# A change to a kernel

A Trainium2 kernel in raw Bass. Each change is traced through the code before it is run; then its result is given, and at the end why.

## The inputs

From the reference program:

~~~python
kernel_name = 'mk_adaln_ffn_d2_seqx_r8_c5d1bc'
~~~

The reference program's inputs, by name, type and shape:

~~~text
x: float32 [64, 32, 512]
cond_128: float32 [64, 128]
fside_S_0: float32 [32]
L0_cond_W0: float32 [128, 128]
L0_cond_b0: float32 [128]
L0_cond_W1: float32 [128, 128]
L0_cond_b1: float32 [128]
L0_cond_W2: float32 [128, 8]
L0_cond_b2: float32 [8]
L0_cond_weight: float32 [8, 32, 32, 1]
L0_cond_bias_k: float32 [8, 32]
L0_ffn_gate_w: float32 [8, 512]
L0_ffn_base_w: float32 [512, 512]
L0_ffn_base_b: float32 [512]
L0_ffn_lora_A: float32 [8, 16, 512]
L0_ffn_lora_B: float32 [8, 512, 16]
L1_cond_weight: float32 [32, 8, 9]
L1_cond_c_weight: float32 [32, 128]
L1_ffn_router_w: float32 [4, 512]
L1_ffn_A: float32 [4, 16, 512]
L1_ffn_B: float32 [4, 512, 16]
~~~

## The kernel

This version passes the check below. Parts that the changes do not touch are left out, as marked.

~~~python
from contextlib import ExitStack
import concourse.bass as bass
from concourse import mybir
F32 = mybir.dt.float32
F32R = mybir.dt.float32r
ALU = mybir.AluOpType
ACT = mybir.ActivationFunctionType
AX_X = mybir.AxisListType.X
P = 128
G = 4
TG = 4
C = 32
BT = P // C
D = 512
DC = D // P
NB = 64
TT = G * TG
TOK = TG * P
K0 = 8
# ... lines 20 to 24 left out
LG = ER0 + E0
WX = LG + D
HX = LG + P
PJ = ER1 + E1
QE, QO = 5, 4
NE, NO = QE * PJ, QO * PJ
TAPS = QE + QO
# ... lines 32 to 34 left out
A_COND, A_W0, A_W1, A_W2, A_B0, A_B1, A_B2, A_MB, A_N = 0, 64, 192, 320, 328, 329, 330, 338, 466
S_CTX, S_FS, S_BB, S_N = 0, 128, 129, 133
def two_layer_mixer(nc: bass.Bass, xT, early, wrep, lgw, wT, wrow, lbT, az, tapw, b1T, side, out):
    with ExitStack() as ctx:
        def sb(name, shape, dt=F32):
            return ctx.enter_context(nc.sbuf_tensor(name, shape, dt))
        def sem(name):
            return ctx.enter_context(nc.semaphore(name))
# ... lines 43 to 48 left out
        early_s = sb("early_s", [P, A_N])
        wrep_s = sb("wrep_s", [P, C, K0])
        side_s = sb("side_s", [P, S_N])
        lgw_s = sb("lgw_s", [P, DC, LG])
        x1T = sb("x1T", [P, 2, DC, TOK])
        x1_flat = x1T[:, :, :, :].rearrange("p a c n -> p a (c n)")
        wT_s = x1_flat[:, 0, :].rearrange("p (c o) -> p c o", c=DC)
        az_s = x1_flat[:, 1, 0:4 * NE].rearrange("p (m h e) -> p m h e", m=2, h=2)
        lbT_s = x1_flat[:, 1, 4 * NE:4 * NE + D]
        outb = sb("outb", [P, DC, TOK])
        out_flat = outb[:, :, :].rearrange("p c n -> p (c n)")
        tapw_s = out_flat[:, 0:TAPS * P]
        b1T_s = out_flat[:, TAPS * P:TAPS * P + D]
# ... lines 62 to 64 left out
        ue = s_sb
# ... lines 66 to 69 left out
        agg = late[:, 0:TT * C].rearrange("p (t o) -> p t o", o=C)
# ... lines 71 to 80 left out
        place_r = sb("place_r", [NB, BT, C])
        attT = sb("attT", [K0, NB])
        mixT = sb("mixT", [P, TT, BT, C])
        mixbias = sb("mixbias", [P, TT])
        ctxbias = sb("ctxbias", [P, TT])
        lg_sum = sb("lg_sum", [P, LG])
        pj_sum = sb("pj_sum", [P, PJ])
        sum_w = sb("sum_w", [P, DC])
        row_b = sb("row_b", [KB, TOK], F32R)
        xw_h = sb("xw_h", [P, DC, WX], F32R)
        xw_l = sb("xw_l", [P, DC, WX], F32R)
        base_h, base_l = xw_h[:, :, LG:WX], xw_l[:, :, LG:WX]
        lb_h = sb("lb_h", [P, D], F32R)
        lb_l = sb("lb_l", [P, D], F32R)
        sw_h = sb("sw_h", [P, 2, NE], F32R)
        sw_l = sb("sw_l", [P, 2, NE], F32R)
        uw_h = sb("uw_h", [P, 2, NE], F32R)
        uw_l = sb("uw_l", [P, 2, NE], F32R)
        vw_h = sb("vw_h", [P, 2, NO], F32R)
        vw_l = sb("vw_l", [P, 2, NO], F32R)
        tap_h = sb("tap_h", [P, TAPS, P], F32R)
        tap_l = sb("tap_l", [P, TAPS, P], F32R)
        b1_h = sb("b1_h", [P, D], F32R)
# ... lines 104 to 108 left out
        lgs, p0 = xp[:, :, 0:LG], xp[:, :, LG:WX]
        lw = sb("lw", [P, TG, ER0])
        lwTh = sb("lwTh", [P, TOK], F32R)
        lwTl = sb("lwTl", [P, TOK], F32R)
        x1Th = sb("x1Th", [P, DC, TOK], F32R)
        x1Tl = sb("x1Tl", [P, DC, TOK], F32R)
        xs = sb("xs", [P, 2, 2, P])
        xs_flat = xs[:, :, :, :].rearrange("p a h n -> p (a h n)")
        obc = xs_flat[0:K0, :].rearrange("k (b o) -> k b o", o=C)
        xsh = sb("xsh", [P, 2, TOK], F32R)
# ... lines 119 to 129 stand in the diff
            return (xTh, xTl) if g else (x1Th, x1Tl)
        def x1_parts(i):
            return (x1Th, x1Tl) if i < G - 1 else (xTh, xTl)
        def sum_parts(i):
            return (xsh, xsl) if i < G - 1 else (xw_h[:, 0:2, 0:TOK], xw_l[:, 0:2, 0:TOK])
        xs_last = xT_s[:, 0, 0:2, :]
        above = sb("above", [P, TG * E0 * 2 * E0])
        eq = sb("eq", [P, TG * E0 * E0])
        prod_half = above[:, 0:TG // 2 * C * K0].rearrange("p (t o k) -> p t o k", t=TG // 2, o=C)
# ... lines 139 to 147 left out
        ps = ctx.enter_context(nc.psum_tensor("ps", [P, 8, 512], F32))
        Y = (0, 1, 0, 1)
        DLT = (0, 1, 2, 3)
        DLT_LAST = ((4, 0, 0, TOK), (5, 1, 0, TOK), (0, 2, 0, TOK), (1, 3, 0, TOK // 2), (6, 3, TOK // 2, TOK))
        XLG = (0, 1)
        LGM = (6, 0)
        P0 = (2, 3, 4, 5)
        LWT, PJB, MWT = 6, 7, 7
        RING = (2, 3, 4, 5)
        HID, ATT, LGS = 7, 6, 1
# ... lines 158 to 164 stand in the diff
            return RING[(3 * t + "SUV".index(k)) % len(RING)]
        def cols(t):
            return slice(t * P, (t + 1) * P)
        def lg_cols(t):
            return slice(t % 2 * LG, (t % 2 + 1) * LG)
        consts, const_step, ident_ok, out_act, place_step, place_ok, warm_ok, zero_ok = (
            sem(n) for n in ("consts", "const_step", "ident_ok", "out_act", "place_step", "place_ok", "warm_ok", "zero_ok"))
        in_early, in_wrep, in_lgw, in_side, in_lb, in_az, in_tap, in_b1 = (
            sem(f"in_{n}") for n in ("early", "wrep", "lgw", "side", "lb", "az", "tap", "b1"))
        in_base = [sem(f"in_base{c}") for c in range(DC)]
        in_wrow = [sem(f"in_wrow{c}") for c in range(DC)]
        xT_in = [[sem(f"xT_in{a}{c}") for c in range(DC)] for a in range(2)]
# ... lines 177 to 184 stand in the diff
                             "tap_hi", "tap_lo", "b1_hi", "b1_lo"))
        lgt_ok, lgsum_mm, lgsum_ok, azt_ok, wsum_ok, brow_mm, xb_ok, ctx_mm, ctx_ok, pjsum_mm, pjsum_ok, pj_ctx_ok = (
            sem(n) for n in ("lgt_ok", "lgsum_mm", "lgsum_ok", "azt_ok", "wsum_ok", "brow_mm", "xb_ok", "ctx_mm", "ctx_ok",
                             "pjsum_mm", "pjsum_ok", "pj_ctx_ok"))
        x_hi, x_lo, xl_mm, xl_ok, xa_mm, xa_ok, p0_mm, p0_ok, lg_mm, lg_ok, lgw_hi, lgw_lo = (
            sem(n) for n in ("x_hi", "x_lo", "xl_mm", "xl_ok", "xa_mm", "xa_ok", "p0_mm", "p0_ok", "lg_mm", "lg_ok",
                             "lgw_hi", "lgw_lo"))
        gate0_step, dif0_ok, ex0_ok, lw_ok, lwT_mm, lwT_hi, lwT_lo = (
            sem(n) for n in ("gate0_step", "dif0_ok", "ex0_ok", "lw_ok", "lwT_mm", "lwT_hi", "lwT_lo"))
        y_mm, x1_ok, x1_hi, x1_lo, xs_ok, xs_hi, xs_lo = (
            sem(n) for n in ("y_mm", "x1_ok", "x1_hi", "x1_lo", "xs_ok", "xs_hi", "xs_lo"))
        s_mm, u_mm, v_mm, s_ok, ze_ok, zo_ok, ze_hi, zo_hi, ze_lo, zo_lo, z_last = (
            sem(n) for n in ("s_mm", "u_mm", "v_mm", "s_ok", "ze_ok", "zo_ok", "ze_hi", "zo_hi", "ze_lo", "zo_lo", "z_last"))
# ... lines 198 to 204 stand in the diff
            if where is ps:
                return ps[rows, MWT, 0:TG // 2 * P].rearrange("p (q n) -> p q n", n=P)
            return mwT[rows, :].rearrange("p (q a n) -> p q a n", a=2, n=P)[:, :, a, :]
        def x1_part(i, n):
            hi, lo = x1_parts(i)
            if i < G - 1:
                return x1T[:, i % 2, :, cols(n)], hi[:, :, cols(n)], lo[:, :, cols(n)]
# ... lines 212 to 218 left out
        block = ctx.enter_context(nc.Block())
        @block.sync
        def _(sp):
            def load_xT(g, c):
                sp.dma_start(xT_s[:, g % 2, c, :], xT[g, :, c, :]).then_inc(xT_in[g % 2][c], 16)
            sp.dma_start(early_s[:, :], early).then_inc(in_early, 16)
            sp.dma_start(lgw_s[:, :, :], lgw).then_inc(in_lgw, 16)
# ... lines 226 to 239 stand in the diff
                if g + 2 < G:
                    for c in range(DC):
                        sp.wait_ge(x1_ok, DC * g + c + 1)
                        load_xT(g + 2, c)
                if g:
                    for c in range(DC):
                        sp.wait_ge(out_ok, DC * (g - 1) + c + 1)
                        sp.dma_start(out[g - 1, :, c, :], outb[:, c, :]).then_inc(out_done[c], 16)
            for n, (bank, c, first, end) in enumerate(DLT_LAST):
                if n % 2 == 0:
                    sp.wait_ge(out_ok, DC * (G - 1) + n // 2 + 1)
                    sp.dma_start(out[G - 1, :, c, first:end], outb[:, c, first:end]).then_inc(out_done[c], 16)
            for c in range(DC):
                sp.wait_ge(out_done[c], 16 * (G if c < DC - 1 else G + 1))
        @block.gpsimd
        def _(pool):
# ... lines 256 to 268 left out
            def bias_rows(g):
                if g == 1:
                    pool.wait_ge(obc_lo, 1)
                elif g:
                    pool.wait_ge(xs_lo, TG * g)
                b0 = g * TG * BT
                nc.gpsimd.tensor_tensor(obc, attT[:, b0:b0 + TG * BT].unsqueeze(2).to_broadcast([K0, TG * BT, C]),
                                        early_s[0:K0, A_MB:A_MB + C].unsqueeze(1).to_broadcast([K0, TG * BT, C]),
                                        ALU.mult).then_inc(obc_ok, 1)
            def context(g):
                nc.gpsimd.tensor_tensor(pj_ctx[:, :, :], pj_sum[:, :].unsqueeze(1).to_broadcast([P, TG, PJ]),
                                        ctxbias[:, TG * g:TG * (g + 1)].unsqueeze(2).to_broadcast([P, TG, PJ]),
                                        ALU.mult).then_inc(pj_ctx_ok, 1)
            def x_low(g, c):
                pool.wait_ge(x_hi, DC * g + c + 1)
                hi, lo = x_parts(g)
                nc.gpsimd.tensor_tensor(lo[:, c, :], xT_s[:, g % 2, c, :], hi[:, c, :].bitcast(F32),
                                        ALU.subtract).then_inc(x_lo, 1)
            def z_low(p, t):
                pool.wait_ge(ze_hi, TG * p + t + 1)
                nc.gpsimd.tensor_tensor(zl[:, t, 0:QE, :].rearrange("p k e -> p (k e)"), zf[:, t % 2, 0:NE],
                                        zh[:, t, 0:QE, :].bitcast(F32).rearrange("p k e -> p (k e)"),
                                        ALU.subtract).then_inc(ze_lo, 1)
                pool.wait_ge(zo_hi, TG * p + t + 1)
                nc.gpsimd.tensor_tensor(zl[:, t, QE:TAPS, :].rearrange("p k e -> p (k e)"), zf[:, t % 2, NE:NE + NO],
                                        zh[:, t, QE:TAPS, :].bitcast(F32).rearrange("p k e -> p (k e)"),
                                        ALU.subtract).then_inc(zo_lo, 1)
            def x1_low(i, n):
                pool.wait_ge(x1_hi, TG * i + n + 1)
                full, hi, lo = x1_part(i, n)
                nc.gpsimd.tensor_tensor(lo, full, hi.bitcast(F32), ALU.subtract).then_inc(x1_lo, 1)
            def shifted_low(n, lo, full, hi):
                pool.wait_ge(suv_hi, n)
                nc.gpsimd.tensor_tensor(lo, full, hi.bitcast(F32), ALU.subtract).then_inc(suv_lo, 1)
            pool.wait_ge(in_lgw, 16)
            nc.gpsimd.tensor_tensor(lgw_t[:, 0:2, :], lgw_s[:, 0:2, :], lgw_s[:, 2:4, :], ALU.add).then_inc(const_step, 1)
            pool.wait_ge(const_step, 3)
            nc.gpsimd.tensor_tensor(lgw_t[:, 2, :], lgw_t[:, 0, :], lgw_t[:, 1, :], ALU.add).then_inc(lgt_ok, 1)
# ... lines 307 to 340 stand in the diff
                    for c in range(DC):
                        x_low(n, c)
                    if i == 1:
                        pool.wait_ge(ctx_ok, 1)
                        pool.wait_ge(pjsum_ok, 1)
                        pool.wait_ge(mix_ok, BT * G)
                        context(0)
                    for t in range(TG):
                        z_low(p, t)
                        x1_low(i, t)
                    bias_rows(n)
                else:
                    for c in range(DC):
                        x1_low(i, c)
# ... lines 355 to 365 left out
        def _(act):
            act.dma_start(wrep_s[:, :, :], wrep).then_inc(in_wrep, 16)
            act.wait_ge(warm_ok, 1)
            nc.scalar.activation(warm[:, :], warm[:, :], ACT.Gelu)
            def x_high(g, c):
                act.wait_ge(xT_in[g % 2][c], 16 * (g // 2 + 1))
                if g > 1 and c == 0:
                    act.wait_ge(p0_mm, TG * g)
                nc.scalar.activation(x_parts(g)[0][:, c, :], xT_s[:, g % 2, c, :], ACT.Copy).then_inc(x_hi, 1)
            def xl_out(half):
                act.wait_ge(xl_mm, half + 1)
                nc.scalar.activation(lgs[:, 2 * half:2 * half + 2, :],
                                     ps[:, XLG[half], 0:2 * LG].rearrange("p (t e) -> p t e", e=LG),
                                     ACT.Copy).then_inc(xl_ok, 1)
            def xa_out(g, t):
                act.wait_ge(xa_mm, TG * (g - 1) + t + 1)
                if t == 0:
                    act.wait_ge(lw_ok, g)
                    act.wait_ge(y_mm, DC * (g - 1) + 1)
                nc.scalar.activation(xp[:, t, 0:HX], ps[:, P0[t], 0:HX], ACT.Copy).then_inc(xa_ok, 1)
            def p0_out(g, t):
                act.wait_ge(p0_mm, TG * g + t + 1)
                if g == 0:
                    if t == 0:
                        act.wait_ge(agg_ok, 1)
                    nc.scalar.activation(p0[:, t, :], ps[:, P0[t], :], ACT.Copy).then_inc(p0_ok, 1)
                else:
                    nc.scalar.activation(xp[:, t, HX:WX], ps[:, P0[t], 0:WX - HX], ACT.Copy).then_inc(p0_ok, 1)
            def s_out(p, t):
# ... lines 395 to 397 left out
                nc.scalar.activation(s_sb[:, t % 2, :], ps[:, ring(t, "S"), 0:NE], ACT.Copy).then_inc(s_ok, 1)
            def z_high(p, t):
# ... lines 400 to 402 left out
                nc.scalar.activation(zh[:, t, 0:QE, :].rearrange("p k e -> p (k e)"), zf[:, t % 2, 0:NE],
                                     ACT.Copy).then_inc(ze_hi, 1)
                act.wait_ge(zo_ok, TG * p + t + 1)
                nc.scalar.activation(zh[:, t, QE:TAPS, :].rearrange("p k e -> p (k e)"), zf[:, t % 2, NE:NE + NO],
                                     ACT.Copy).then_inc(zo_hi, 1)
            def gate_exp(i, g, dif_ok, ex_ok):
                act.wait_ge(dif_ok, i + 1)
                nc.scalar.activation(g["ex"][:, :, :], g["dif"][:, :, :], ACT.Exp).then_inc(ex_ok, 1)
            def lwT_high(i):
                act.wait_ge(lwT_mm, i + 1)
                nc.scalar.activation(lwTh[:, :], ps[:, LWT, :], ACT.Copy).then_inc(lwT_hi, 1)
            def x1_high(i, n):
# ... lines 415 to 422 left out
                nc.scalar.activation(hi, full, ACT.Copy).then_inc(x1_hi, 1)
            def sums_high(i, n):
                act.wait_ge(xs_ok, TG * i + n + 1)
                even, odd, full, hi, lo = sum_part(i, n)
                nc.scalar.activation(hi, full, ACT.Copy).then_inc(xs_hi, 1)
            def mwT_high(p):
                act.wait_ge(mwT_mm, p + 1)
                for a in range(2):
                    nc.scalar.activation(mw_half(mwT, 0, a), mw_half(ps, a, a), ACT.Copy).then_inc(mwT_hi, 1)
            def bias_high(g):
                act.wait_ge(obc_ok, g + 1)
                if g:
# ... lines 435 to 441 stand in the diff
                                         ACT.Copy).then_inc(mix_ok, 1)
            def base_high(c):
                act.wait_ge(in_base[c], 16)
                nc.scalar.activation(base_h[:, c, :], wT_s[:, c, :], ACT.Copy).then_inc(base_hi, 1)
            act.wait_ge(in_early, 16)
# ... lines 447 to 452 stand in the diff
            act.wait_ge(att_max, 1)
            nc.scalar.activation(att_e[:, :], ps[0:NB, ATT, 0:K0], ACT.Exp, bias=att_m[:, :],
                                 accum_out=att_s[:, :]).then_inc(att_exp, 1)
            x_high(0, 0)
            base_high(0)
            act.wait_ge(attT_mm, 1)
            nc.scalar.activation(attT[:, :], attT_b, ACT.Copy).then_inc(attT_ok, 1)
# ... lines 460 to 506 stand in the diff
            p0_out(1, 0)
            p0_out(1, 1)
            sums_high(0, 0)
            sums_high(0, 1)
            p0_out(1, 2)
            lwT_high(1)
            p0_out(1, 3)
            sums_high(0, 2)
            sums_high(0, 3)
            for i in range(1, G - 1):
                p, n = i - 1, i + 1
                for c in range(DC):
                    x_high(n, c)
# ... lines 520 to 533 left out
                p0_out(n, 0)
                mwT_high(p)
                gate_exp(n, gate0, dif0_ok, ex0_ok)
                p0_out(n, 1)
                p0_out(n, 2)
                lwT_high(n)
                p0_out(n, 3)
            act.wait_ge(consts, 2)
            nc.scalar.activation(ident_r[:, :], ident[:, :], ACT.Copy).then_inc(ident_ok, 1)
# ... lines 543 to 567 left out
            for n, (bank, c, first, end) in enumerate(DLT_LAST):
                if n % 2:
                    act.wait_ge(d_mm, DC * p + n + 1)
                    act.wait_ge(out_done[c], 16 * p)
                    nc.scalar.activation(outb[:, c, first:end], ps[:, bank, 0:end - first], ACT.Copy).then_inc(out_act, 1)
                    act.wait_ge(out_act, n // 2 + 1)
                    act.dma_start(out[G - 1, :, c, first:end], outb[:, c, first:end]).then_inc(out_done[c], 16)
        @block.vector
        def _(dve):
            GATE_STEPS = 7
            def gates(i, g, logits, e, scale, step_sem, dif_ok, ex_ok):
# ... lines 579 to 604 left out
            def minus(lo, full, hi):
                return nc.vector.tensor_tensor(lo, full, hi.bitcast(F32), ALU.subtract)
            def mix_sum(step, prod, t0, n):
                nc.vector.tensor_tensor(prod, attb[:, t0:t0 + n, :].unsqueeze(2).to_broadcast([P, n, C, K0]),
                                        wrep_s[:, :, :].unsqueeze(1).to_broadcast([P, n, C, K0]),
                                        ALU.mult).then_inc(prod_ok, 1)
                dve.wait_ge(prod_ok, step)
                nc.vector.reduce_sum(agg[:, t0:t0 + n, :], prod, AX_X).then_inc(agg_ok, 1)
            def mix_half(g, half):
                step = MIX_STEPS[g - 1] + half + 1
                dve.wait_ge(agg_ok, step - 1)
                mix_sum(step, prod_half, TG * g + half * TG // 2, TG // 2)
# ... lines 617 to 632 left out
            def lwT_low(i):
                dve.wait_ge(lwT_hi, i + 1)
                minus(lwTl[:, :], ps[:, LWT, :], lwTh[:, :]).then_inc(lwT_lo, 1)
            def bias_low(g):
                dve.wait_ge(obc_hi, g + 1)
                minus(row_b[32:32 + K0, :], xs_flat[0:K0, :], row_b[0:K0, :]).then_inc(obc_lo, 1)
            def bias_x(i, c):
# ... lines 640 to 642 left out
                if i == 0:
                    dve.wait_ge(xl_mm, 2)
                    dve.wait_ge(wsum_ok, DC)
                nc.vector.scalar_tensor_tensor(out=xT_s[:, i % 2, c, :], in0=ps[:, BROW[i], :], scalar=sum_w[:, c:c + 1],
                                               in1=xT_s[:, i % 2, c, :], op0=ALU.mult, op1=ALU.add).then_inc(xb_ok, 1)
            def make_x1(i, c):
                dve.wait_ge(y_mm, DC * i + c + 1)
                dve.wait_ge(xb_ok, DC * i + c + 1)
                nc.vector.scalar_tensor_tensor(out=x1T[:, i % 2, c, :], in0=ps[:, Y[c], :],
                                               scalar=side_s[:, S_BB + c:S_BB + c + 1], in1=xT_s[:, i % 2, c, :],
                                               op0=ALU.add, op1=ALU.add).then_inc(x1_ok, 1)
            def z_full(p, t):
# ... lines 655 to 662 left out
                nc.vector.tensor_tensor(zf[:, t % 2, 0:NE], ps[:, ring(t, "U"), 0:NE], s_sb[:, t % 2, :],
                                        ALU.add).then_inc(ze_ok, 1)
                dve.wait_ge(v_mm, TG * p + t + 1)
                nc.vector.tensor_tensor(zf[:, t % 2, NE:NE + NO], ps[:, ring(t, "V"), 0:NO], s_sb[:, t % 2, 0:NO],
                                        ALU.add).then_inc(zo_ok, 1)
            def route1(p):
                dve.wait_ge(pj_mm, p + 1)
                dve.wait_ge(pj_ctx_ok, p + 1)
                nc.vector.tensor_tensor(pj[:, :, :], ps[:, PJB, 0:TG * PJ].rearrange("p (t e) -> p t e", e=PJ),
                                        pj_ctx[:, :, :], ALU.add).then_inc(pj_ok, 1)
# ... lines 673 to 676 left out
                nc.vector.tensor_tensor(mw[:, :, :].rearrange("p t (e r) -> p t e r", r=R),
                                        pj[:, :, 0:ER1].rearrange("p t (e r) -> p t e r", r=R),
                                        gate1["w"][:, :, :].unsqueeze(3).to_broadcast([P, TG, E1, R]),
                                        ALU.mult).then_inc(mw_ok, 1)
            def mwT_low(p):
                for a in range(2):
                    dve.wait_ge(mwT_hi, 2 * p + a + 1)
                    minus(mw_half(mwT, 1, a), mw_half(ps, a, a), mw_half(mwT, 0, a)).then_inc(mwT_lo, 1)
            def make_out(p, c):
# ... lines 686 to 688 left out
                nc.vector.tensor_tensor(outb[:, c, :], ps[:, DLT[c], :], x1T[:, p % 2, c, :], ALU.add).then_inc(out_ok, 1)
            def sums(i, n):
                if i < G - 1:
# ... lines 692 to 694 left out
                    if n == 0:
                        dve.wait_ge(obc_lo, max(i, 1) + 1)
# ... lines 697 to 699 left out
                nc.vector.tensor_tensor(full, even, odd, ALU.add).then_inc(xs_ok, 1)
            def sums_low(i, n):
                dve.wait_ge(xs_hi, TG * i + n + 1)
                even, odd, full, hi, lo = sum_part(i, n)
                minus(lo, full, hi).then_inc(xs_lo, 1)
            def x_low(c):
                dve.wait_ge(x_hi, c + 1)
                hi, lo = x_parts(0)
                minus(lo[:, c, :], xT_s[:, 0, c, :], hi[:, c, :]).then_inc(x_lo, 1)
            def base_low(c):
                dve.wait_ge(base_hi, c + 1)
                minus(base_l[:, c, :], wT_s[:, c, :], base_h[:, c, :]).then_inc(base_lo, 1)
            dve.wait_ge(consts, 2)
            by_tile = ident[0:NB, 0:NB].rearrange("b (t j) -> b t j", j=BT)
            nc.vector.reduce_sum(tile_of[:, :], by_tile, AX_X).then_inc(place_step, 1)
# ... lines 715 to 720 stand in the diff
            nc.vector.reciprocal(att_r[:, :], att_s[:, :]).then_inc(att_inv, 1)
            dve.wait_ge(att_inv, 1)
            nc.vector.tensor_scalar(att_n[:, :], att_e[:, :], att_r[:, 0:1], None, ALU.mult).then_inc(att_ok, 1)
            nc.vector.scalar_tensor_tensor(out=att_d[:, :, :], in0=att_e[:, :].unsqueeze(1).to_broadcast([NB, TT, K0]),
                                           scalar=att_r[:, 0:1], in1=tile_of[:, :].unsqueeze(2).to_broadcast([NB, TT, K0]),
                                           op0=ALU.mult, op1=ALU.mult).then_inc(att_ok, 1)
            x_low(0)
            base_low(0)
            x_low(1)
            base_low(1)
# ... lines 731 to 772 stand in the diff
            route0(1)
            sums(0, 0)
            sums(0, 1)
            bias_x(1, 0)
            lwT_low(1)
            sums_low(0, 0)
            sums(0, 2)
# ... lines 780 to 862 left out
        def _(pe):
            def keep_busy(bank, n):
                for _ in range(n):
                    nc.tensor.matmul(ps[:, bank, 0:2 * P], ones_r[:, :], ones_r[:, :].unsqueeze(1).to_broadcast([P, 2, P]),
                                     start=True, stop=True)
            def hi_lo(dst, stationary, moving, start=True, stop=True):
                n = len(stationary)
                for c in range(n):
# ... lines 871 to 873 left out
                    last = nc.tensor.matmul(dst, sl, mh, start=False, stop=stop and c == n - 1)
# ... lines 875 to 877 left out
            def x_logits(c):
                pe.wait_ge(in_lgw, 16)
                pe.wait_ge(xT_in[0][c], 16)
                for t in range(TG):
                    last = nc.tensor.matmul(ps[:, XLG[t // 2], lg_cols(t)], xT_s[:, 0, c, cols(t)], lgw_s[:, c, :],
                                            start=c + t % 2 == 0, stop=c == DC - 1 and t % 2 == 1)
                    if c == DC - 1 and t % 2:
                        last.then_inc(xl_mm, 1)
            def mix_logits(i, t):
# ... lines 887 to 896 left out
                pe.wait_ge(mix_ok, BT * (i + 1) if i < 2 else BT * G)
                nc.tensor.matmul(ps[:, LGM[t // 2], lg_cols(t)], mixer(i, t), lgs[:, t, :],
                                 start=True, stop=True).then_inc(lg_mm, 1)
            def x_first(g, t, chunks=range(DC)):
                if chunks[0] == 0:
                    if g == 1:
                        pe.wait_ge(p0_ok, t + 1)
                        pe.wait_ge(lgw_lo, 1)
                    elif t == 0:
                        pe.wait_ge(zo_ok, TG * (g - 1) - 1)
                    elif t == 1:
                        pe.wait_ge(s_ok, TG * (g - 1))
                    elif t == 2:
                        pe.wait_ge(ze_ok, TG * (g - 1))
                    else:
                        pe.wait_ge(zo_ok, TG * (g - 1))
                hi, lo = x_parts(g)
                for c in chunks:
                    pe.wait_ge(x_lo, DC * g + c + 1)
                    last = hi_lo(ps[:, P0[t], 0:HX], [(hi[:, c, cols(t)], lo[:, c, cols(t)])],
                                 [(xw_h[:, c, 0:HX], xw_l[:, c, 0:HX])], start=c == 0, stop=c == DC - 1)
                if chunks[-1] == DC - 1:
                    last.then_inc(xa_mm, 1)
            def x_base(g, t, chunks=range(DC)):
                first = HX if g else LG
                hi, lo = x_parts(g)
                for c in chunks:
                    if g == 0:
                        pe.wait_ge(x_lo, c + 1)
                        pe.wait_ge(base_lo, c + 1)
                    elif c == 0:
                        pe.wait_ge(xa_ok, TG * (g - 1) + t + 1)
                    last = hi_lo(ps[:, P0[t], 0:WX - first], [(hi[:, c, cols(t)], lo[:, c, cols(t)])],
                                 [(xw_h[:, c, first:WX], xw_l[:, c, first:WX])], start=c == 0, stop=c == DC - 1)
                if chunks[-1] == DC - 1:
                    last.then_inc(p0_mm, 1)
            def turn_lw(i):
                pe.wait_ge(lw_ok, i + 1)
                for t in range(TG):
                    last = nc.tensor.transpose(ps[:, LWT, cols(t)], lw[:, t, :], ident[:, :])
                last.then_inc(lwT_mm, 1)
            def mix_base(i, c):
# ... lines 939 to 941 left out
                    pe.wait_ge(lg_ok, TG * (i + 1))
                    if i == 0:
                        pe.wait_ge(lgsum_ok, 1)
                    else:
                        pe.wait_ge(x1_ok, DC * i)
                else:
# ... lines 948 to 953 stand in the diff
            def bias_row(i):
                pe.wait_ge(obc_lo, i + 1)
# ... lines 956 to 962 stand in the diff
            def experts0(i, c):
                if c == 0:
                    pe.wait_ge(lwT_lo, i + 1)
                    if i == 0:
                        pe.wait_ge(lb_lo, 1)
                hi_lo(ps[:, Y[c], :], [(lb_h[:, cols(c)], lb_l[:, cols(c)])], [(lwTh[:, :], lwTl[:, :])],
# ... lines 969 to 975 left out
            def project(p, t):
# ... lines 977 to 991 left out
                hi_lo(ps[:, ring(t, "S"), 0:NE], [(sum_h[:, h, cols(t)], sum_l[:, h, cols(t)]) for h in range(2)],
                      [(sw_h[:, h, :], sw_l[:, h, :]) for h in range(2)]).then_inc(s_mm, 1)
# ... lines 994 to 997 left out
                hi_lo(ps[:, ring(t, "U"), 0:NE], [(x1_h[:, 2 * h, cols(t)], x1_l[:, 2 * h, cols(t)]) for h in range(2)],
                      [(uw_h[:, h, :], uw_l[:, h, :]) for h in range(2)]).then_inc(u_mm, 1)
# ... lines 1000 to 1006 left out
            def taps(p):
                pe.wait_ge(xb_ok, DC * (p + 2))
                for ready, odd, ks in ((ze_lo, False, range(QE)), (zo_lo, True, range(QE, TAPS))):
                    pe.wait_ge(ready, TG * (p + 1))
                    last = hi_lo(ps[:, PJB, 0:TG * PJ], [(tap_h[:, k, :], tap_l[:, k, :]) for k in ks],
                                 [(zh[:, :, k, :], zl[:, :, k, :]) for k in ks], start=not odd, stop=odd)
                last.then_inc(pj_mm, 1)
            def turn_mw(p):
                pe.wait_ge(mw_ok, p + 1)
                for q in range(TG // 2):
                    last = nc.tensor.transpose(ps[:, MWT, q * P:(q + 1) * P],
                                               mw[:, 2 * q:2 * q + 2, :].rearrange("p a e -> p (a e)"), ident[:, :])
                last.then_inc(mwT_mm, 1)
# ... lines 1020 to 1050 left out
            def add_experts(n):
# ... lines 1052 to 1055 left out
                nc.tensor.matmul(dst, b1_h[:, cols(c)], mwT[:, first:end], start=False, stop=False)
                nc.tensor.matmul(dst, b1_l[:, cols(c)], mwT[:, first:end], start=False, stop=True).then_inc(d_mm, 1)
            def last_taps():
                even, odd = range(QE), range(QE, TAPS)
                pe.wait_ge(mwT_lo, 2 * (G - 1))
                for ready, ks in ((ze_hi, even), (zo_hi, odd)):
                    pe.wait_ge(ready, TG * G)
                    for k in ks:
                        nc.tensor.matmul(ps[:, PJB, 0:TG * PJ], tap_h[:, k, :], zh[:, :, k, :], start=k == 0, stop=False)
                        nc.tensor.matmul(ps[:, PJB, 0:TG * PJ], tap_l[:, k, :], zh[:, :, k, :], start=False, stop=False)
                for ready, ks in ((ze_lo, even), (zo_lo, odd)):
                    pe.wait_ge(ready, TG * G - 1)
                    pe.wait_ge(z_last, 1 if ks is even else 2)
                    for k in ks:
                        last = nc.tensor.matmul(ps[:, PJB, 0:TG * PJ], tap_h[:, k, :], zl[:, :, k, :],
                                                start=False, stop=k == TAPS - 1)
                last.then_inc(pj_mm, 1)
            pe.wait_ge(consts, 1)
            keep_busy(4, 12)
            pe.wait_ge(in_early, 16)
            nc.tensor.matmul(ps[:, HID, 0:NB], early_s[:, A_W0:A_W0 + P], early_s[:, A_COND:A_COND + NB],
                             start=True, stop=True).then_inc(h1_mm, 1)
            keep_busy(4, 2)
            pe.wait_ge(h1_ok, 1)
            nc.tensor.matmul(ps[:, HID, 0:NB], early_s[:, A_W1:A_W1 + P], h1T[:, :], start=True, stop=True).then_inc(h2_mm, 1)
            pe.wait_ge(consts, 3)
            nc.tensor.matmul(ps[0:NB, ATT, 0:K0], ones[0:1, 0:NB], early_s[0:1, A_B2:A_B2 + K0], start=True, stop=False)
# ... lines 1083 to 1088 stand in the diff
            pe.wait_ge(place_ok, 1)
# ... lines 1090 to 1126 stand in the diff
            bias_row(1)
            x_base(1, 2)
            turn_lw(1)
            x_base(1, 3)
            for i in range(1, G - 1):
                p, n = i - 1, i + 1
                make_y(i)
                for t in range(TG):
                    project(p, t)
                x_first(n, 0)
                x_first(n, 1)
                taps(p)
                x_first(n, 2)
                x_first(n, 3)
# ... lines 1141 to 1175 left out
def kernel(**inputs):
# ... lines 1177 to 1194 left out
    early[0:K0, A_MB:A_MB + P] = _np.tile(a["L0_cond_bias_k"], (1, BT))
    side = _np.zeros((P, S_N), _np.float32)
    side[:, S_CTX:S_CTX + P] = _np.tile(a["L1_cond_c_weight"].T, (1, BT))
    side[:, S_FS] = _np.tile(a["fside_S_0"], BT)
# ... lines 1199 to 1206 left out
    rows = _np.concatenate([a["L1_ffn_A"].reshape(ER1, D), a["L1_ffn_router_w"]], 0).T
    padded = _np.zeros((D + 16, PJ), _np.float32)
    padded[4:4 + D] = rows
    az = _np.zeros((P, 2, 2, QE, PJ), _np.float32)
# ... lines 1211 to 1236 left out
~~~

## The check

Each version is built for the chip and then run in the instruction-level simulator with its race detector on. The run must end, and the outputs must be finite and agree with the reference within bounds. A version can fail by a data race, a semaphore race, a deadlock, NaN or inf, wrong values, a read of memory that it has not written, or a refusal by the build. The simulator fills memory that was never written with NaN and refuses most reads of bytes that still belong to an earlier tile.

## Change 1, to the kernel above

~~~diff
--- before.py
+++ after.py
@@ -119,11 +119,13 @@
         xsl = sb("xsl", [P, 2, TOK], F32R)
         zh = sb("zh", [P, TG, TAPS, PJ], F32R)
         zl = sb("zl", [P, TG, TAPS, PJ], F32R)
+        att_last = sb("att_last", [P, TG, K0])
         mwT = sb("mwT", [P, TOK], F32R)
         prods = [p0[:, :, 0:C * K0].rearrange("p t (o k) -> p t o k", o=C),
                  x1_flat[:, 0, 0:TG * C * K0].rearrange("p (t o k) -> p t o k", t=TG, o=C)]
+        prod_last = x1_flat[:, 0, TG * C * K0:2 * TG * C * K0].rearrange("p (t o k) -> p t o k", t=TG, o=C)
         ud = sb("ud", [P, 2, NO])
-        wrow_s = p0
+        wrow_s = outb
         lgw_t = lw[:, :, :].rearrange("p t e -> p (t e)")[:, 0:3 * LG].rearrange("p (c e) -> p c e", c=3)
         az_t = sb("az_t", [P, 3, PJ])
         def x_parts(g):
@@ -158,7 +160,7 @@
         BROW = (6, 7, 7, 7)
         attT_b = ps[0:K0, 6, 0:NB]
         mixb_b = ps[:, 6, 0:NB]
-        ctx_b = ps[:, 6, NB:2 * NB]
+        ctx_b = ps[:, 1, P:P + NB]
         attb_b = ps[:, 7, 0:TT * K0]
         psum_b = ps[:, 1, 0:PJ]
         def ring(t, k):
@@ -177,8 +179,8 @@
         out_done = [sem(f"out_done{c}") for c in range(DC)]
         h1_mm, h1_ok, h2_mm, h2_ok, att_mm, att_max, att_exp, att_inv, att_ok = (
             sem(n) for n in ("h1_mm", "h1_ok", "h2_mm", "h2_ok", "att_mm", "att_max", "att_exp", "att_inv", "att_ok"))
-        attb_mm, attT_mm, attT_ok, prod_ok, agg_ok, mix_ok, mixb_mm, mixb_ok, obc_ok, obc_hi, obc_lo = (
-            sem(n) for n in ("attb_mm", "attT_mm", "attT_ok", "prod_ok", "agg_ok", "mix_ok",
+        attb_mm, attl_ok, tree_ok, aggl_ok, attT_mm, attT_ok, prod_ok, agg_ok, mix_ok, mixb_mm, mixb_ok, obc_ok, obc_hi, obc_lo = (
+            sem(n) for n in ("attb_mm", "attl_ok", "tree_ok", "aggl_ok", "attT_mm", "attT_ok", "prod_ok", "agg_ok", "mix_ok",
                              "mixb_mm", "mixb_ok", "obc_ok", "obc_hi", "obc_lo"))
         base_hi, base_lo, lb_hi, lb_lo, dif_ok, suv_hi, suv_lo, tap_hi, tap_lo, b1_hi, b1_lo = (
             sem(n) for n in ("base_hi", "base_lo", "lb_hi", "lb_lo", "dif_ok", "suv_hi", "suv_lo",
@@ -198,7 +200,7 @@
         pj_mm, pj_ok, gate1_step, dif1_ok, ex1_ok, mw_ok, mwT_mm, mwT_hi, mwT_lo, d_mm, out_ok = (
             sem(n) for n in ("pj_mm", "pj_ok", "gate1_step", "dif1_ok", "ex1_ok", "mw_ok",
                              "mwT_mm", "mwT_hi", "mwT_lo", "d_mm", "out_ok"))
-        MIX_STEPS = (1, 2, 4, 6)
+        MIX_STEPS = (1, 2, 4)
         attb = attb_b.rearrange("p (t k) -> p t k", k=K0)
         def mw_half(where, half, a):
             rows = slice(half * ER1, (half + 1) * ER1)
@@ -226,14 +228,14 @@
             for c in range(DC):
                 load_xT(0, c)
                 sp.dma_start(wT_s[:, c, :], wT[:, c, :]).then_inc(in_base[c], 16)
-            sp.dma_start(side_s[:, :], side).then_inc(in_side, 16)
-            sp.dma_start(az_s, az).then_inc(in_az, 16)
+            for c in range(DC):
+                load_xT(1, c)
             sp.dma_start(lbT_s, lbT).then_inc(in_lb, 16)
             for c in range(DC):
-                load_xT(1, c)
-            sp.wait_ge(agg_ok, 1)
-            for c in range(DC):
                 sp.dma_start(wrow_s[:, c, :], wrow[:, c, :]).then_inc(in_wrow[c], 16)
+            sp.dma_start(az_s, az).then_inc(in_az, 16)
+            sp.dma_start(side_s[:, :], side).then_inc(in_side, 16)
+            sp.wait_ge(wsum_ok, DC)
             sp.dma_start(tapw_s, tapw).then_inc(in_tap, 16)
             sp.dma_start(b1T_s, b1T).then_inc(in_b1, 16)
             for g in range(G):
@@ -307,34 +309,47 @@
             pool.wait_ge(in_early, 16)
             pool.wait_ge(attT_ok, 1)
             bias_rows(0)
+            pool.wait_ge(base_lo, DC)
+            x_low(1, 0)
+            x_low(1, 1)
+            pool.wait_ge(lw_ok, 1)
+            x_low(1, 2)
+            x_low(1, 3)
+            pool.wait_ge(attl_ok, 1)
+            pool.wait_ge(in_wrep, 16)
+            nc.gpsimd.tensor_tensor(prod_last, att_last[:, :, :].unsqueeze(2).to_broadcast([P, TG, C, K0]),
+                                    wrep_s[:, :, :].unsqueeze(1).to_broadcast([P, TG, C, K0]), ALU.mult).then_inc(tree_ok, 1)
+            pool.wait_ge(tree_ok, 1)
+            nc.gpsimd.tensor_tensor(prod_last[:, :, :, 0:4], prod_last[:, :, :, 0:4], prod_last[:, :, :, 4:8],
+                                    ALU.add).then_inc(tree_ok, 1)
+            pool.wait_ge(tree_ok, 2)
+            nc.gpsimd.tensor_tensor(prod_last[:, :, :, 0:2], prod_last[:, :, :, 0:2], prod_last[:, :, :, 2:4],
+                                    ALU.add).then_inc(tree_ok, 1)
+            pool.wait_ge(tree_ok, 3)
+            nc.gpsimd.tensor_tensor(agg[:, TG * (G - 1):TT, :], prod_last[:, :, :, 0], prod_last[:, :, :, 1],
+                                    ALU.add).then_inc(aggl_ok, 1)
             pool.wait_ge(in_az, 16)
             nc.gpsimd.tensor_tensor(ue[:, :, :], az_s[:, 0, :, :], az_s[:, 1, :, :], ALU.subtract).then_inc(dif_ok, 1)
+            nc.gpsimd.tensor_tensor(ud[:, :, :], az_s[:, 0, :, PJ:NE], az_s[:, 1, :, 0:NO], ALU.subtract).then_inc(dif_ok, 1)
             nc.gpsimd.tensor_tensor(az_t[:, 0:2, :], az_s[:, 0, :, 2 * PJ:3 * PJ], az_s[:, 1, :, 2 * PJ:3 * PJ],
                                     ALU.add).then_inc(const_step, 1)
             pool.wait_ge(const_step, 4)
             nc.gpsimd.tensor_tensor(az_t[:, 2, :], az_t[:, 0, :], az_t[:, 1, :], ALU.add).then_inc(azt_ok, 1)
-            pool.wait_ge(base_lo, DC)
-            x_low(1, 0)
-            x_low(1, 1)
-            pool.wait_ge(lb_lo, 1)
-            x_low(1, 2)
-            x_low(1, 3)
-            nc.gpsimd.tensor_tensor(ud[:, :, :], az_s[:, 0, :, PJ:NE], az_s[:, 1, :, 0:NO], ALU.subtract).then_inc(dif_ok, 1)
             shifted_low(1, sw_l[:, :, :], az_s[:, 1, :, :], sw_h[:, :, :])
             pool.wait_ge(dif_ok, 1)
             shifted_low(2, uw_l[:, :, :], ue[:, :, :], uw_h[:, :, :])
             pool.wait_ge(dif_ok, 2)
             shifted_low(3, vw_l[:, :, :], ud[:, :, :], vw_h[:, :, :])
             bias_rows(1)
+            pool.wait_ge(lw_ok, 2)
+            for t in range(TG):
+                x1_low(0, t)
             pool.wait_ge(tap_hi, 1)
             nc.gpsimd.tensor_tensor(tap_l[:, :, :].rearrange("p k c -> p (k c)"), tapw_s,
                                     tap_h[:, :, :].bitcast(F32).rearrange("p k c -> p (k c)"),
                                     ALU.subtract).then_inc(tap_lo, 1)
             pool.wait_ge(b1_hi, 1)
             nc.gpsimd.tensor_tensor(b1_l[:, :], b1T_s, b1_h[:, :].bitcast(F32), ALU.subtract).then_inc(b1_lo, 1)
-            pool.wait_ge(lw_ok, 2)
-            for t in range(TG):
-                x1_low(0, t)
             for i in range(1, G):
                 p, n = i - 1, i + 1
                 if n < G:
@@ -435,7 +450,10 @@
                     act.wait_ge(brow_mm, g)
                 nc.scalar.activation(row_b[0:K0, :], xs_flat[0:K0, :], ACT.Copy).then_inc(obc_hi, 1)
             def mix_place(g):
-                act.wait_ge(agg_ok, MIX_STEPS[g])
+                if g < G - 1:
+                    act.wait_ge(agg_ok, MIX_STEPS[g])
+                else:
+                    act.wait_ge(aggl_ok, 1)
                 for j in range(BT):
                     rows = slice(j * C, (j + 1) * C)
                     nc.scalar.activation(mixT[rows, TG * g:TG * (g + 1), j, :], agg[rows, TG * g:TG * (g + 1), :],
@@ -447,6 +465,8 @@
             act.wait_ge(h1_mm, 1)
             nc.scalar.activation(h1T[:, :], ps[:, HID, 0:NB], ACT.Gelu,
                                  bias=early_s[:, A_B0:A_B0 + 1]).then_inc(h1_ok, 1)
+            act.wait_ge(in_lgw, 16)
+            nc.scalar.activation(xw_h[:, :, 0:LG], lgw_s[:, :, :], ACT.Copy).then_inc(lgw_hi, 1)
             act.wait_ge(h2_mm, 1)
             nc.scalar.activation(h2T[:, :], ps[:, HID, 0:NB], ACT.Gelu,
                                  bias=early_s[:, A_B1:A_B1 + 1]).then_inc(h2_ok, 1)
@@ -460,47 +480,54 @@
             for c in range(1, DC):
                 x_high(0, c)
                 base_high(c)
+            act.wait_ge(attb_mm, 1)
+            nc.scalar.activation(att_last[:, :, :], attb[:, TG * (G - 1):TT, :], ACT.Copy).then_inc(attl_ok, 1)
             act.wait_ge(zero_ok, 1)
             mix_place(0)
             xl_out(0)
             xl_out(1)
-            nc.scalar.activation(xw_h[:, :, 0:LG], lgw_s[:, :, :], ACT.Copy).then_inc(lgw_hi, 1)
-            act.wait_ge(in_az, 16)
-            nc.scalar.activation(sw_h[:, :, :], az_s[:, 1, :, :], ACT.Copy).then_inc(suv_hi, 1)
             x_high(1, 0)
             x_high(1, 1)
             act.wait_ge(lgsum_mm, 1)
             nc.scalar.activation(lg_sum[:, :], ps[:, LGS, 0:LG], ACT.Copy).then_inc(lgsum_ok, 1)
             act.wait_ge(zero_ok, 2)
             bias_high(0)
+            x_high(1, 2)
+            x_high(1, 3)
             gate_exp(0, gate0, dif0_ok, ex0_ok)
             act.wait_ge(in_lb, 16)
             nc.scalar.activation(lb_h[:, :], lbT_s, ACT.Copy).then_inc(lb_hi, 1)
-            x_high(1, 2)
-            x_high(1, 3)
-            act.wait_ge(dif_ok, 1)
-            nc.scalar.activation(uw_h[:, :, :], ue[:, :, :], ACT.Copy).then_inc(suv_hi, 1)
+            for t in range(TG):
+                p0_out(0, t)
+            lwT_high(0)
             for c in range(DC):
                 act.wait_ge(in_wrow[c], 16)
                 nc.scalar.activation(wrow_s[:, c, :], wrow_s[:, c, :], ACT.Copy,
                                      accum_out=sum_w[:, c:c + 1]).then_inc(wsum_ok, 1)
-            act.wait_ge(wsum_ok, DC)
-            for t in range(TG):
-                p0_out(0, t)
-            lwT_high(0)
-            act.wait_ge(in_tap, 16)
-            nc.scalar.activation(tap_h[:, :, :].rearrange("p k c -> p (k c)"), tapw_s, ACT.Copy).then_inc(tap_hi, 1)
-            act.wait_ge(in_b1, 16)
-            nc.scalar.activation(b1_h[:, :], b1T_s, ACT.Copy).then_inc(b1_hi, 1)
+            act.wait_ge(in_az, 16)
+            nc.scalar.activation(sw_h[:, :, :], az_s[:, 1, :, :], ACT.Copy).then_inc(suv_hi, 1)
+            mix_place(1)
+            act.wait_ge(dif_ok, 1)
+            nc.scalar.activation(uw_h[:, :, :], ue[:, :, :], ACT.Copy).then_inc(suv_hi, 1)
             act.wait_ge(dif_ok, 2)
             nc.scalar.activation(vw_h[:, :, :], ud[:, :, :], ACT.Copy).then_inc(suv_hi, 1)
-            for g in range(1, G):
+            for g in range(2, G):
                 mix_place(g)
             for t in range(TG):
                 xa_out(1, t)
             bias_high(1)
             act.wait_ge(pjsum_mm, 1)
             nc.scalar.activation(pj_sum[:, :], psum_b, ACT.Copy).then_inc(pjsum_ok, 1)
+            act.wait_ge(in_side, 16)
+            for j in range(BT):
+                rows = slice(j * C, (j + 1) * C)
+                last = nc.scalar.activation(ctxbias[rows, :], ctx_b[rows, j:NB:BT], ACT.Identity,
+                                            bias=side_s[rows, S_FS:S_FS + 1])
+            last.then_inc(ctx_ok, 1)
+            act.wait_ge(in_tap, 16)
+            nc.scalar.activation(tap_h[:, :, :].rearrange("p k c -> p (k c)"), tapw_s, ACT.Copy).then_inc(tap_hi, 1)
+            act.wait_ge(in_b1, 16)
+            nc.scalar.activation(b1_h[:, :], b1T_s, ACT.Copy).then_inc(b1_hi, 1)
             for t in range(TG):
                 x1_high(0, t)
             gate_exp(1, gate0, dif0_ok, ex0_ok)
@@ -715,6 +742,8 @@
             nc.vector.reduce_sum(place[:, :], by_tile.rearrange("b t j -> b j t"), AX_X).then_inc(place_step, 1)
             dve.wait_ge(place_step, 2)
             nc.vector.tensor_copy(place_r[:, :, :], place[:, :].unsqueeze(2).to_broadcast([NB, BT, C])).then_inc(place_ok, 1)
+            dve.wait_ge(lgw_hi, 1)
+            minus(xw_l[:, :, 0:LG], lgw_s[:, :, :], xw_h[:, :, 0:LG]).then_inc(lgw_lo, 1)
             dve.wait_ge(att_mm, 1)
             nc.vector.reduce_max(att_m[:, :], ps[0:NB, ATT, 0:K0], AX_X, negate=True).then_inc(att_max, 1)
             dve.wait_ge(att_exp, 1)
@@ -731,42 +760,34 @@
             dve.wait_ge(attb_mm, 1)
             dve.wait_ge(in_wrep, 16)
             mix_sum(1, prods[0], 0, TG)
+            x_low(2)
+            base_low(2)
             dve.wait_ge(mixb_mm, 1)
-            dve.wait_ge(ctx_mm, 1)
             for j in range(BT):
                 rows = slice(j * C, (j + 1) * C)
                 last = nc.vector.tensor_copy(mixbias[rows, :], mixb_b[rows, j:NB:BT])
             last.then_inc(mixb_ok, 1)
-            dve.wait_ge(in_side, 16)
-            for j in range(BT):
-                rows = slice(j * C, (j + 1) * C)
-                last = nc.vector.tensor_scalar(ctxbias[rows, :], ctx_b[rows, j:NB:BT],
-                                               side_s[rows, S_FS:S_FS + 1], None, ALU.add)
-            last.then_inc(ctx_ok, 1)
-            x_low(2)
-            base_low(2)
             x_low(3)
             base_low(3)
-            dve.wait_ge(lgw_hi, 1)
-            minus(xw_l[:, :, 0:LG], lgw_s[:, :, :], xw_h[:, :, 0:LG]).then_inc(lgw_lo, 1)
             for t in range(TG):
                 logits(0, t)
             dve.wait_ge(consts, 4)
             route0(0)
             bias_low(0)
+            dve.wait_ge(base_lo, DC)
+            mix_sum(2, prods[1], TG, TG)
             dve.wait_ge(lb_hi, 1)
             minus(lb_l[:, :], lbT_s, lb_h[:, :]).then_inc(lb_lo, 1)
-            dve.wait_ge(base_lo, DC)
-            mix_sum(2, prods[1], TG, TG)
+            lwT_low(0)
             mix_half(2, 0)
-            lwT_low(0)
             mix_half(2, 1)
-            mix_half(3, 0)
-            mix_half(3, 1)
+            dve.wait_ge(in_side, 16)
             for c in range(DC):
                 bias_x(0, c)
+                if c == DC // 2:
+                    dve.wait_ge(aggl_ok, 1)
                 make_x1(0, c)
-            dve.wait_ge(agg_ok, MIX_STEPS[G - 1])
+            dve.wait_ge(agg_ok, MIX_STEPS[G - 2])
             bias_low(1)
             for t in range(TG):
                 logits(1, t)
@@ -948,6 +969,7 @@
                     pe.wait_ge(out_ok, DC * (i - 2) + c + 1)
                 if i == 1 and c == 1:
                     pe.wait_ge(pjsum_ok, 1)
+                    pe.wait_ge(ctx_ok, 1)
                 for t in range(TG):
                     pe.wait_ge(p0_ok, TG * i + t + 1)
                     nc.tensor.matmul(ps[:, Y[c], cols(t)], p0[:, t, cols(c)], mixer(i, t), start=t == 0, stop=False)
@@ -956,7 +978,8 @@
                 if i == 0:
                     pe.wait_ge(lwT_lo, 1)
                 elif i == 1:
-                    pe.wait_ge(prod_ok, MIX_STEPS[G - 1])
+                    pe.wait_ge(prod_ok, MIX_STEPS[G - 2])
+                    pe.wait_ge(attl_ok, 1)
                 else:
                     pe.wait_ge(mwT_lo, 2 * (i - 1))
                 nc.tensor.matmul(ps[:, BROW[i], :], ones_r[0:KB, :], row_b[:, :], start=True, stop=True).then_inc(brow_mm, 1)
@@ -1083,6 +1106,7 @@
             keep_busy(4, 2)
             pe.wait_ge(h2_ok, 1)
             nc.tensor.matmul(ps[0:NB, ATT, 0:K0], h2T[:, :], early_s[:, A_W2:A_W2 + K0], start=False, stop=True).then_inc(att_mm, 1)
+            keep_busy(4, 2)
             x_logits(0)
             pe.wait_ge(att_ok, 1)
             nc.tensor.transpose(attT_b, att_n[:, :], ident[0:NB, 0:NB]).then_inc(attT_mm, 1)
@@ -1090,37 +1114,36 @@
             pe.wait_ge(att_ok, 2)
             nc.tensor.matmul(attb_b, place_r[:, :, :].rearrange("b j c -> b (j c)"),
                              att_d[:, :, :].rearrange("b t k -> b (t k)"), start=True, stop=True).then_inc(attb_mm, 1)
-            x_logits(1)
+            keep_busy(4, 3)
             for t in range(TG):
                 x_base(0, t, (0,))
             pe.wait_ge(attT_ok, 1)
             nc.tensor.matmul(mixb_b, early_s[0:K0, A_MB:A_MB + P], attT[:, :], start=True, stop=True).then_inc(mixb_mm, 1)
-            pe.wait_ge(in_side, 16)
-            nc.tensor.matmul(ctx_b, side_s[:, S_CTX:S_CTX + P], early_s[:, A_COND:A_COND + NB],
-                             start=True, stop=True).then_inc(ctx_mm, 1)
-            x_logits(2)
-            x_logits(3)
+            for c in range(1, DC):
+                x_logits(c)
             for t in range(TG):
                 x_base(0, t, (1,))
             pe.wait_ge(xl_ok, 2)
             pe.wait_ge(lgt_ok, 1)
             nc.tensor.matmul(ps[:, LGS, 0:LG], ones[:, :], lgw_t[:, 2, :], start=True, stop=True).then_inc(lgsum_mm, 1)
             pe.wait_ge(mixb_ok, 1)
-            pe.wait_ge(ctx_ok, 1)
             for t in range(TG):
                 mix_logits(0, t)
             for c in range(2, DC):
                 for t in range(TG):
                     x_base(0, t, (c,))
             turn_lw(0)
-            for c in range(DC):
+            for chunks in ((0, 1), (2, 3)):
                 for t in range(TG):
-                    x_first(1, t, (c,))
+                    x_first(1, t, chunks)
             make_y(0)
             for t in range(TG):
                 mix_logits(1, t)
             pe.wait_ge(azt_ok, 1)
+            pe.wait_ge(in_side, 16)
             pe.wait_ge(x1_ok, DC)
+            nc.tensor.matmul(ctx_b, side_s[:, S_CTX:S_CTX + P], early_s[:, A_COND:A_COND + NB],
+                             start=True, stop=True).then_inc(ctx_mm, 1)
             nc.tensor.matmul(psum_b, ones[:, :], az_t[:, 2, :], start=True, stop=True).then_inc(pjsum_mm, 1)
             x_base(1, 0)
             x_base(1, 1)
~~~

### Trace

1. Hunks in order.
- `att_last` [P,4,8] fp32 (128 B per partition) and `prod_last` (`x1_flat` plane 0, columns 1024:2048) are new. `wrow_s` moves from `p0` to `outb`.
- `ctx_b` moves from bank 6 to bank 1, columns 128:192.
- Semaphores `attl_ok`, `tree_ok`, `aggl_ok` are added; `MIX_STEPS` loses 6.
- SP reorders its loads and gates `tapw`/`b1T` on `wsum_ok`.
- Pool: `x_low(1,*)` comes earlier, a tree sum makes the last `agg` group, `ud` moves up, `x1_low(0,*)` precedes `tap_l`.
- ACT: `mix_place(3)` waits `aggl_ok`; `lgw_hi`, the `attb` copy, `wsum`, `mix_place(1)`, `ctxbias` and taps move or are added.
- DVE: `lgw_lo` is early, `ctxbias` and two `mix_half` calls go, `lwT_low(0)` moves, and an `aggl_ok` wait is added inside the x1 loop.
- PE: extra `keep_busy(4, ...)`, `ctx_b` matmul late, `x_first` chunks in pairs, new waits on `ctx_ok` and `attl_ok`.

2. `wrow_s = outb`. Does anything else own those bytes? `tapw_s` and `b1T_s` are views of `outb`. SP now has `sp.wait_ge(wsum_ok, DC)` before both loads. Each `wsum_ok` increment comes from the in-place ACT copy of chunk c, which itself waited `in_wrow[c]`. At value 4 all four DMA writes and ACT accesses have ended. The shape [P,4,512] fits the chunk indexing. Closed.

3. `p0` loses its wrow use. `p0_out(0,0)` waits `agg_ok` 1, after which `prods[0]` is no longer read. The removed `act.wait_ge(wsum_ok, DC)` guarded only the old alias. The reader of `sum_w`, `bias_x(0,c)`, still waits `wsum_ok` DC.

4. `prod_last` overlays `wT_s` chunks 2 and 3. Pool waits `base_lo` 4 first; `base_low` waits `base_hi`, so both readers are done. Can DVE overwrite it early? `make_x1(0,c)` writes flat columns 512c to 512c+511; c=0,1 cover 0:1024 (`prods[1]`, DVE's own, drained by the `agg_ok` waits of the later halves). For c=2, `dve.wait_ge(aggl_ok, 1)` precedes the write, and `aggl_ok` comes from Pool's last reading instruction. Closed.

5. The Pool tree: the product increments `tree_ok` to 1, the 8-to-4 fold to 2, the 4-to-2 fold to 3, and each next one waits 1, 2, 3. The folds write elements 0:4 and 0:2 over themselves and read disjoint upper elements. The sum of eight is complete. Operands are all SBUF fp32, so the no-PSUM rule for GpSimd in the Trainium skill (PSUM page) is met; this is why ACT copies `attb` first. `att_last` is written before `attl_ok`, and `in_wrep` is waited.

6. Last `agg` group: Pool writes tiles 12:16, and `mix_place(3)` waits `aggl_ok`. DVE writes tiles 0:12: steps 1, 2, then `mix_half(2,0)`=3 and `mix_half(2,1)`=4, matching `MIX_STEPS[2]`=4. `bias_low(1)` and `bias_row(1)` use index G-2=2, value 4. No index 3 remains. What else shares `late` is in left-out lines.

7. Bank 7 holds `attb_b`. Its next writer, `bias_row(1)`, waits `prod_ok` 4 and `attl_ok` 1, so DVE and ACT readers are both ended. Do the readers meet each other? The ACT copy waits only `attb_mm`; DVE `mix_sum(1)` waits `attb_mm` and `in_wrep`. Nothing orders these two reads of bank 7. The Trainium skill's PSUM page says ACT and DVE reads of one bank and quadrant in the same cycle collide on hardware. Neither read changes data, so it is no memory-order race in the usual sense. ACT first does `x_high`/`base_high` for c=1..3, while DVE does `x_low`/`base_low` for 0 and 1 then `mix_sum(1)`; overlap is possible but not certain. This remains the open risk; whether the detector counts read against read is not shown.

8. `ctx_b` in bank 1. Prior users: `XLG[1]`, `LGS`, and `Y[1]`, `Y[3]` of `make_y(0)`. PE waits `x1_ok` DC, so DVE has read every Y bank; `lgsum_ok` is waited earlier. The two matmuls, 128:192 then 0:PJ, both have start=True: the second clears bits, not data, and neither accumulates. PJ must stay at or below 128 for no overlap; `PJB, 0:TG * PJ` in one 512-column bank gives exactly that bound. ACT waits `pjsum_mm` 1, which follows the ctx matmul; the skill's TensorE page states that MATMULs complete in program order. Nobody needs `ctx_mm`. The next writer, `make_y(1)` at c=1, waits `pjsum_ok` and `ctx_ok`. Closed.

9. `ctxbias` on ACT: each row block is 32 partitions, `j:NB:BT` gives 16 columns = TT, and the bias is a [32,1] slice after `in_side`. The fourth instruction carries `ctx_ok`; the ACT queue is strict FIFO. Pool's `context(0)` waits it. DVE's `make_x1` reads `side_s` after its own `in_side` wait.

10. Plane 1 of `x1_flat` (`az_s`, `lbT_s`) until `make_x1(1,c)`: that waits `xb_ok`, so `bias_x(1,c)`, `brow_mm` 2, `obc_lo` 2, `obc_hi` 2 and `obc_ok` 2. Pool's `bias_rows(1)` follows all its `az_s` reads, and ACT's `bias_high(1)` follows `sw_h`. The `lb_l` read is earlier on DVE. Closed.

11. `dif_ok`: `ue` then `ud`, both Pool, back to back; ACT waits 1 then 2. Increments come from one engine in sequence. `const_step` 4 is still reached by the `az_t` instruction. `suv_hi` order sw, uw, vw matches `shifted_low(1..3)`.

12. `x_lo` is shared by DVE (first four) and Pool. Pool waits `base_lo` 4, and `base_low(3)` follows `x_low(3)` on DVE, so the fifth increment cannot precede the fourth.

13. Cycle hunt, start. DVE waits `lgw_hi` before `att_max`; ACT makes it after `h1_ok`, needing only `in_lgw` and `h1_mm`. PE's `x_base(0,t,(0,))` needs `x_lo` 1 and `base_lo` 1, both before `mix_sum(1)`. `mixb_mm` needs `attT_ok`. For c=1, DVE has done `base_low(1)`. `mix_logits(0)` needs `mix_ok` 4 from `agg_ok` 1. No cycle.

14. Cycle hunt, middle. Pool waits `lw_ok` 1 before `x_low(1,2)`: `route0(0)` needs `gate_exp(0)`, whose predecessors `x_high(1,2..3)` need only loads SP issued without waits. ACT then does `p0_out(0,*)`, `lwT_high(0)` and wsum. `make_y(0)` needs `lwT_lo` and `lb_lo`, both before DVE's `aggl_ok` wait. Pool reaches `aggl_ok` with `attl_ok` long done. `mix_logits(1)` needs `mix_ok` 8 from `mix_place(1)` after `agg_ok` 2. ACT's `pjsum_mm` wait needs `x1_ok` 4, hence `aggl_ok`. Good.

15. Cycle hunt, end. Pool's `lw_ok` 2 wait needs `gate_exp(1)`; ACT does tap and b1 copies before it, fed by SP after `wsum_ok`. `x1_low(0)` does not need `tap_lo`. No cycle.

16. `keep_busy(4, 2)` and `(4, 3)` write bank 4 before `x_base(0,2)` starts it afresh, and no other engine reads it then. `x_first(1,t,(0,1))` for all t, then `(2,3)`: each t has its own bank, start only at c=0; `last.then_inc` fires for chunk 3 in t order. `x_first` waits `lgw_lo`, now early.

17. Weighing: no cycle, no stale read and no count fault is found. The riskiest new access is Pool's `prod_last`, closed by `dve.wait_ge(aggl_ok, 1)`. The unordered ACT and DVE reads of bank 7 are the one residue, possible only. The forecast is a pass.

Verdict before the run: it passes the check (chance of passing: 77 in 100).

### Result

The version failed with a data race.

~~~text
PsumBankConflict: PSUM bank conflict (core 0): DVE READ(ps) and the earlier Activation READ(ps) both use PSUM bank 7, partitions 0-31, and nothing orders them: the earlier instruction is Activation instruction #16 and engine DVE is only synchronized with Activation instructions through #11.
Prior Instruction I-343 : ACT Activation wait:S[attb_mm]>=1 out=[dt.float32@att_last_set:[[32, 128], [1, 32]]] in=[dt.float32@ps_set+3680:[[4096, 128], [1, 32]], 0, 1, 0] func=ActivationFunctionType.Copy  update:S[attl_ok]++1
Current Instruction I-758 : DVE TensorTensor wait:S[in_wrep]>=16 out=[dt.float32@xp_set+136:[[2592, 128], [648, 4], [1, 256]]] in=[dt.float32@ps_set+3584:[[4096, 128], [8, 4], [0, 32], [1, 8]], dt.float32@wrep_s_set:[[256, 128], [0, 4], [1, 256]]] op=AluOpType.mult  update:S[prod_ok]++1
~~~

## Trying a fix

Step 7 found it: Activation #16, the `attb` copy updating `attl_ok`, and DVE's `mix_sum(1)` product, writing `prods[0]` and updating `prod_ok`, both read bank 7, partitions 0-31, with DVE synchronized only through #11. The later DVE reads of `attb` need ordering too.

~~~diff
--- before.py
+++ after.py
@@ -482,4 +482,5 @@
                 base_high(c)
             act.wait_ge(attb_mm, 1)
+            act.wait_ge(prod_ok, 1)
             nc.scalar.activation(att_last[:, :, :], attb[:, TG * (G - 1):TT, :], ACT.Copy).then_inc(attl_ok, 1)
             act.wait_ge(zero_ok, 1)
@@ -776,4 +777,5 @@
             bias_low(0)
             dve.wait_ge(base_lo, DC)
+            dve.wait_ge(attl_ok, 1)
             mix_sum(2, prods[1], TG, TG)
             dve.wait_ge(lb_hi, 1)
~~~

The copy now follows the first DVE product, and every later DVE read of `attb` follows the copy. The first product needs only ACT work placed before the copy, and the copy needs nothing later from DVE, so no cycle forms. The second `prod_ok` increment follows the counted one on DVE. Chief remaining risk: another race that this fault hid, perhaps through a left-out alias of `late` or `xTh`. A pass is likely. Chance of passing: 80 in 100.

The patched version passed the check.

The run confirms that the named pair was the fault and that no later one stops the check; the patched version was not run on a chip. The new `prod_ok` wait cures it and gives up the copy's overlap with the first product. "The later DVE reads of `attb` need ordering too" is false as a reason for a new wait: `bias_low(0)` already waits `obc_hi` 1, set by `bias_high(0)` behind the copy. The added `attl_ok` wait is therefore redundant. Alternatively, `attl_ok` could be waited before `mix_sum(1)`; that version was not run.

## Why change 1 failed

The rule is the one on the Trainium skill's PSUM page: two engines' accesses to one bank and quadrant must be ordered, reads against reads included, disjoint columns too. Before the change ACT did not read `attb`; its readers stood in DVE's one queue. By that page, overlapping ACT and DVE reads on trn2 raise `PSUM_COLLISION` and mostly return wrong data, so a chip would be harmed whenever the two overlap.

The trace in hindsight. Step 7 found the exact pair and the missing order, then left it as "the open risk; whether the detector counts read against read is not shown", and step 17 called it "possible only". Two things were assumed: that a read pair without a change of data is no race, and that uncertain overlap softens the verdict. The detector asks for an order, not for an overlap in time, and the message confirms step 7's finding that no wait, direct or through a chain, gave one.

Step 7's claim for the later writer holds, because `bias_row(1)` waits both `prod_ok` and `attl_ok`. The cycle hunt of steps 13 to 15 also stands for the patched version: the copy waits for a product that needs only earlier ACT work.

To carry over. When a change moves or adds a PSUM access, read or write, on an engine, list every other engine's access to that bank and quadrant, reads too, and require an order between each pair, by a wait or a chain of waits. A shared wait on the producer orders neither reader against the other, and disjoint columns do not help.
